# Pool-engine work placed between the indirect scatter and gather DMAs of the expert dispatch, with a scratch buffer for it

A Trainium2 kernel in raw Bass, reviewed for correctness before it was run.

## The reference

~~~python
import numpy as np
import jax
import jax.numpy as jnp
def _softmax(x, axis=-1):
    return jax.nn.softmax(x, axis=axis)
def _gelu(x):
    return jax.nn.gelu(x, approximate=True)
def _silu(x):
    return jax.nn.silu(x)
def _sigmoid(x):
    return jax.nn.sigmoid(x)
def _layernorm(x, axis=-1, eps=1e-05):
    m = jnp.mean(x, axis=axis, keepdims=True)
    v = jnp.var(x, axis=axis, keepdims=True)
    return (x - m) / jnp.sqrt(v + eps)
def _scatter_add(tgt, idx, src, axis=0):
    return tgt.at[idx].add(src)
def _segment_sum(src, seg, n):
    return jax.ops.segment_sum(src, seg, n)
kernel_name = 'mk_macaron_d1_jaxref_r8_ffa20f'
def setup_inputs(seed: int=0):
    np.random.seed(seed)
    _w = jnp.asarray
    def _L0_attn_setup():
        import jax, jax.numpy as jnp
        import numpy as np
        B, S, E, H = (2, 256, 128, 16)
        D = E // H
        key = jax.random.key(seed)
        ks = jax.random.split(key, 8)
        hidden_states = jax.random.normal(ks[0], (B, S, E), dtype=jnp.float32)
        Wq = jax.random.normal(ks[1], (E, E), dtype=jnp.float32) * 0.02
        Wk = jax.random.normal(ks[2], (E, E), dtype=jnp.float32) * 0.02
        Wv = jax.random.normal(ks[3], (E, E), dtype=jnp.float32) * 0.02
        bq = jnp.zeros((E,), jnp.float32)
        bk = jnp.zeros((E,), jnp.float32)
        bv = jnp.zeros((E,), jnp.float32)
        eye = jnp.eye(E, dtype=jnp.float32)
        Wfq = eye + jax.random.normal(ks[4], (E, E), dtype=jnp.float32) * 0.02
        Wfk = eye + jax.random.normal(ks[5], (E, E), dtype=jnp.float32) * 0.02
        bfq = jnp.zeros((E,), jnp.float32)
        bfk = jnp.zeros((E,), jnp.float32)
        return dict(hidden_states=hidden_states, Wq=Wq, bq=bq, Wk=Wk, bk=bk, Wv=Wv, bv=bv, Wfq=Wfq, bfq=bfq, Wfk=Wfk, bfk=bfk)
    _L0_attn_in = _L0_attn_setup()
    def _L0_ffn_setup():
        import jax, jax.numpy as jnp
        import numpy as np
        E = 32
        K = 4
        H = 128
        F = 128
        LIMIT = 7.0
        ALPHA = 1.702
        EPS = 1e-05
        def _rmsnorm(x, scale):
            t = x * jax.lax.rsqrt(jnp.mean(x * x, axis=-1, keepdims=True) + EPS)
            return t * scale
        def _swiglu(h):
            glu = jnp.minimum(h[..., ::2], LIMIT)
            lin = jnp.clip(h[..., 1::2], -LIMIT, LIMIT)
            return glu * jax.nn.sigmoid(ALPHA * glu) * (lin + 1.0)
        key = jax.random.key(seed)
        ks = jax.random.split(key, 8)
        B, S = (1, 128)
        x = jax.random.normal(ks[0], (B, S, H), dtype=jnp.float32)
        norm_scale = jnp.ones((H,), dtype=jnp.float32)
        gate_w = jax.random.normal(ks[1], (E, H), dtype=jnp.float32) * 0.02
        gate_b = jnp.zeros((E,), dtype=jnp.float32)
        w1 = jax.random.normal(ks[2], (E, 2 * F, H), dtype=jnp.float32) * 0.02
        b1 = jnp.zeros((E, 2 * F), dtype=jnp.float32)
        w2 = jax.random.normal(ks[3], (E, H, F), dtype=jnp.float32) * 0.02
        b2 = jnp.zeros((E, H), dtype=jnp.float32)
        return {'x': x, 'norm_scale': norm_scale, 'gate_w': gate_w, 'gate_b': gate_b, 'w1': w1, 'b1': b1, 'w2': w2, 'b2': b2}
    _L0_ffn_in = _L0_ffn_setup()
    _d = {'L0_attn_hidden_states': _L0_attn_in['hidden_states'], 'L0_attn_Wq': _L0_attn_in['Wq'], 'L0_attn_bq': _L0_attn_in['bq'], 'L0_attn_Wk': _L0_attn_in['Wk'], 'L0_attn_bk': _L0_attn_in['bk'], 'L0_attn_Wv': _L0_attn_in['Wv'], 'L0_attn_bv': _L0_attn_in['bv'], 'L0_attn_Wfq': _L0_attn_in['Wfq'], 'L0_attn_bfq': _L0_attn_in['bfq'], 'L0_attn_Wfk': _L0_attn_in['Wfk'], 'L0_attn_bfk': _L0_attn_in['bfk'], 'L0_ffn_norm_scale': _L0_ffn_in['norm_scale'], 'L0_ffn_gate_w': _L0_ffn_in['gate_w'], 'L0_ffn_gate_b': _L0_ffn_in['gate_b'], 'L0_ffn_w1': _L0_ffn_in['w1'], 'L0_ffn_b1': _L0_ffn_in['b1'], 'L0_ffn_w2': _L0_ffn_in['w2'], 'L0_ffn_b2': _L0_ffn_in['b2']}
    _x0 = _d['L0_attn_hidden_states']
    _d['L0_attn_hidden_states'] = jax.random.normal(jax.random.fold_in(jax.random.key(seed), 1), (16, 256, 128), dtype=_x0.dtype)
    del _x0
    return _d
def reference(L0_attn_hidden_states, L0_attn_Wq, L0_attn_bq, L0_attn_Wk, L0_attn_bk, L0_attn_Wv, L0_attn_bv, L0_attn_Wfq, L0_attn_bfq, L0_attn_Wfk, L0_attn_bfk, L0_ffn_norm_scale, L0_ffn_gate_w, L0_ffn_gate_b, L0_ffn_w1, L0_ffn_b1, L0_ffn_w2, L0_ffn_b2):
    def _L0_attn_ref(hidden_states, Wq, bq, Wk, bk, Wv, bv, Wfq, bfq, Wfk, bfk):
        import jax, jax.numpy as jnp
        import numpy as np
        B, S, E, H = (2, 256, 128, 16)
        D = E // H
        b, s, e = hidden_states.shape
        d = e // H
        q = jax.nn.softmax((hidden_states @ Wq.T + bq) @ Wfq.T + bfq, axis=-1)
        k = jax.nn.softmax((hidden_states @ Wk.T + bk) @ Wfk.T + bfk, axis=-1)
        v = hidden_states @ Wv.T + bv
        split = lambda t: t.reshape(b, s, H, d).transpose(0, 2, 1, 3)
        q, k, v = (split(q), split(k), split(v))
        scores = jnp.einsum('bhsd,bhtd->bhst', q, k)
        probs = scores / jnp.sum(scores, axis=-1, keepdims=True)
        ctx = jnp.einsum('bhst,bhtd->bhsd', probs, v)
        return ctx.transpose(0, 2, 1, 3).reshape(b, s, e)
    def _L0_ffn_ref(x, norm_scale, gate_w, gate_b, w1, b1, w2, b2):
        import jax, jax.numpy as jnp
        import numpy as np
        E = 32
        K = 4
        H = 128
        F = 128
        LIMIT = 7.0
        ALPHA = 1.702
        EPS = 1e-05
        def _rmsnorm(x, scale):
            t = x * jax.lax.rsqrt(jnp.mean(x * x, axis=-1, keepdims=True) + EPS)
            return t * scale
        def _swiglu(h):
            glu = jnp.minimum(h[..., ::2], LIMIT)
            lin = jnp.clip(h[..., 1::2], -LIMIT, LIMIT)
            return glu * jax.nn.sigmoid(ALPHA * glu) * (lin + 1.0)
        B, S, _ = x.shape
        t = _rmsnorm(x, norm_scale)
        g = t @ gate_w.T + gate_b
        tf = t.reshape(-1, H)
        gf = g.reshape(-1, E)
        T = tf.shape[0]
        vals, idx = jax.lax.top_k(gf, K)
        w = jax.nn.softmax(vals, axis=-1)
        combine = jnp.zeros((T, E), dtype=tf.dtype).at[jnp.arange(T)[:, None], idx].add(w)
        h1 = jnp.einsum('th,efh->tef', tf, w1) + b1
        h = _swiglu(h1)
        hw = h * combine[:, :, None]
        out = jnp.einsum('tef,ehf->th', hw, w2) + combine @ b2
        return x + out.reshape(B, S, H)
    x = L0_attn_hidden_states
    x = x + 0.5 * _L0_ffn_ref(_layernorm(x, axis=-1), L0_ffn_norm_scale, L0_ffn_gate_w, L0_ffn_gate_b, L0_ffn_w1, L0_ffn_b1, L0_ffn_w2, L0_ffn_b2)
    x = x + _L0_attn_ref(_layernorm(x, axis=-1), L0_attn_Wq, L0_attn_bq, L0_attn_Wk, L0_attn_bk, L0_attn_Wv, L0_attn_bv, L0_attn_Wfq, L0_attn_bfq, L0_attn_Wfk, L0_attn_bfk)
    x = x + 0.5 * _L0_ffn_ref(_layernorm(x, axis=-1), L0_ffn_norm_scale, L0_ffn_gate_w, L0_ffn_gate_b, L0_ffn_w1, L0_ffn_b1, L0_ffn_w2, L0_ffn_b2)
    return x
_drawn_inputs = setup_inputs
def setup_inputs(seed=0):
    import zlib
    import numpy as np
    out = dict(_drawn_inputs(seed))
    spreads = {'L0_attn_bq': (0.0, 0.1),
     'L0_attn_bk': (0.0, 0.1),
     'L0_attn_bv': (0.0, 0.1),
     'L0_attn_bfq': (0.0, 0.1),
     'L0_attn_bfk': (0.0, 0.1),
     'L0_ffn_norm_scale': (1.0, 0.2),
     'L0_ffn_gate_b': (0.0, 0.1),
     'L0_ffn_b1': (0.0, 0.1),
     'L0_ffn_b2': (0.0, 0.1)}
    factors = {}
    for name, (base, spread) in spreads.items():
        noise = np.random.default_rng([zlib.crc32(name.encode()), seed]).standard_normal(out[name].shape)
        drawn = base * np.exp(spread * noise) if base else spread * noise
        out[name] = jnp.asarray(drawn.astype(out[name].dtype))
    for name, factor in factors.items():
        out[name] = (out[name] * factor).astype(out[name].dtype)
    return out
~~~

## The kernel before

This version passed the check below.

Parts that the change does not touch are left out, as marked.

~~~python
from contextlib import ExitStack
import concourse.bass as bass
from concourse import mybir
P = 128
H = 128
NTOK = 4096
NTILE = NTOK // P
NCHUNK = 2
CT = NTILE // NCHUNK
NE = 32
TOPK = 4
PAIRS = CT * TOPK
GT = 4
EW = 3 * H
ST = -(-(CT * TOPK + NE - 1) // (2 * GT)) * 2 * GT
NG = ST // GT
GW = GT * H
SLOTS = ST * P
NB = CT // 2
NHEAD = 16
HD = H // NHEAD
EPS = 1e-5
LIMIT = 7.0
NPHASE = 2 * NCHUNK
NRG = CT // GT
CG = 4
NCG = CT // CG
KVW = H + NHEAD
NGF = NCHUNK * NG
COMB_A = NGF - CT
COMB_B = 2
CTB = CT * 5 // 8
STORE_LAG = 5
ALU = mybir.AluOpType
ACT = mybir.ActivationFunctionType
F32 = mybir.dt.float32
BF16 = mybir.dt.bfloat16
I32 = mybir.dt.int32
U32 = mybir.dt.uint32
X_AXIS = mybir.AxisListType.X
def sweep(eng, lead, n, tail, body, cut=None, late=None, steps=2):
    for k in range(lead):
        body(k, k % 2, k // 2)
    for first, stop, run in ((lead, cut or n, body), (cut or n, n, late)):
        if first < stop:
            assert (stop - first) % steps == 0 and first % 2 == 0
            with eng.Fori(0, (stop - first) // steps) as i:
                for j in range(steps):
                    run(i * steps + (first + j), j % 2, i * (steps // 2) + (first + j) // 2)
    for k in range(n, n + tail):
        (late or body)(k, k % 2, k // 2)
def live(k, lag, n):
    return not isinstance(k, int) or 0 <= k - lag < n
def wait_count(eng, sem, count):
    if not isinstance(count, int) or count > 0:
        eng.wait_ge(sem, count)
def build(nc, x, wq, bq, wk, bk, wvT, bv, wfqT, bfq, wfkT, bfk,
          nscale, gwT, gate_b, w12T, b1, b2, out, xs, ys):
    with ExitStack() as ctx:
        def sb(name, shape, dt=F32):
            return ctx.enter_context(nc.sbuf_tensor(name, shape, dt))
        def sem(name):
            return ctx.enter_context(nc.semaphore(name))
        X = sb("X", [P, NTILE * H])
        U = sb("U", [P, NTILE * H])
        W = sb("W", [P, NE * EW])
        YG = sb("YG", [P, PAIRS, H])
        xrow = sb("xrow", [P, 2, GW])
        xT = sb("xT", [P, 2, GW])
        glulin = sb("glulin", [P, 2, 2, GW])
        glu, lin = glulin[:, 0], glulin[:, 1]
        swish = sb("swish", [P, 2, GW])
        hid = sb("hid", [P, 2, GW])
        hidT = sb("hidT", [P, 2, GW])
        yrow = sb("yrow", [P, 2, GW])
        ident = sb("ident", [P, P])
        centre = sb("centre", [P, P])
        overH = sb("overH", [3, P], BF16)
        before = sb("before", [P, P], BF16)
        ones = sb("ones", [P, P], BF16)
        parts_on = sb("parts_on", [96, P], BF16)
        expert_no = sb("expert_no", [P, NE], BF16)
        slot_no = sb("slot_no", [NE, ST])
        steps128 = sb("steps128", [NE, CT])
        ends = sb("ends", [NE, NE], BF16)
        starts128 = sb("starts128", [NE, NE], BF16)
        headblock = sb("headblock", [P, H])
        headcol = sb("headcol", [P, NHEAD])
        scale_col = sb("scale_col", [P, 1])
        gw = sb("gw", [P, NE])
        gb_f = sb("gb_f", [96, NE])
        gb_r = sb("gb_r", [96, NE])
        gb_p = sb("gb_p", [96, NE], BF16)
        b1_f = sb("b1_f", [96, 2 * H])
        b1_r = sb("b1_r", [96, 2 * H])
        b1_p = sb("b1_p", [96, 2 * H], BF16)
        b1_3 = sb("b1_3", [3, NE * 2 * H], BF16)
        b2_s = sb("b2_s", [P, H])
        wq_s = sb("wq_s", [P, H])
        wk_s = sb("wk_s", [P, H])
        wfq_s = sb("wfq_s", [P, H])
        wfk_s = sb("wfk_s", [P, H])
        bqk_s = sb("bqk_s", [P, 2])
        qkvW = sb("qkvW", [P, 3 * H])
        abias_f = sb("abias_f", [96, 3 * H])
        abias_r = sb("abias_r", [96, 3 * H])
        abias_p = sb("abias_p", [96, 3 * H], BF16)
        st = sb("st", [P, NTILE * 6])
        sum2 = sb("sum2", [P, CT])
        dif = sb("dif", [P, CT])
        var = sb("var", [P, CT])
        vq = sb("vq", [P, 2 * CT])
        rs = sb("rs", [P, 2 * CT])
        nshift = sb("nshift", [P, CT])
        bscale = sb("bscale", [P, CT])
        bshift = sb("bshift", [P, CT])
        tT = xT
        top = sb("top", [P, CT * 8])
        topi = sb("topi", [P, CT * 8], U32)
        chosen = sb("chosen", [P, NCHUNK * PAIRS * NE], BF16)
        place = sb("place", [P, PAIRS * NE])
        mask = sb("mask", [P, CT * NE], BF16)
        counts = sb("counts", [NE, 1])
        over = sb("over", [NE, CT])
        ntiles = sb("ntiles", [NE, 1], BF16)
        span = sb("span", [NE, 1])
        ended = sb("ended", [NE, ST], BF16)
        eid = sb("eid", [1, NCHUNK * ST], I32)
        base = sb("base", [P, NE])
        where = sb("where", [P, CT * NE])
        pos = sb("pos", [P, PAIRS], I32)
        pos_a = sb("pos_a", [P, PAIRS], I32)
        pos_b = sb("pos_b", [P, PAIRS], I32)
        row = sb("row", [P, NCHUNK * PAIRS], I32)
        dlog = sb("dlog", [P, PAIRS])
        elog = sb("elog", [P, PAIRS])
        esum = sb("esum", [P, CT])
        erec = sb("erec", [P, CT])
        wtop = sb("wtop", [P, NCHUNK * PAIRS])
        arow = sb("arow", [P, 2, 2 * H])
        aT = hidT[:, 0].rearrange("p (s n) -> p s n", s=2)
        nmax = sb("nmax", [P, 2, 4])
        esm = swish[:].rearrange("p s (a h) -> p s a h", a=4)
        ssum = sb("ssum", [P, 2, 4])
        vext = sb("vext", [P, 2, 2, H + 2])
        qT = hidT[:, 1].rearrange("p (s n) -> p s n", s=2)
        kvd = sb("kvd", [P, 2, KVW])
        drec = sb("drec", [P, 2, NHEAD])
        ctxs = sb("ctxs", [P, 2, H])
        PS = ctx.enter_context(nc.psum_tensor("PS", [P, 8, 512], F32))
        TP = [PS[:, 0, :], PS[:, 1, :]]
        H1 = [PS[:, 2:4, :].rearrange("p a n -> p (a n)"), PS[:, 4:6, :].rearrange("p a n -> p (a n)")]
        HT = PS[:, 6, :]
        YP = PS[:, 7, :]
        LOG = [PS[:, 2, 0:GT * NE], PS[:, 5, 0:GT * NE]]
        RANK = PS[:, 3, :]
        CNT = PS[0:NE, 4, 0:1]
        SPAN = PS[0:NE, 4, 2:3]
        BASE = PS[:, 4, 4:4 + NE]
        EID = PS[0:1, 4, 64:64 + ST]
        KV = PS[:, 6, 0:H + 2]
        CTX = PS[:, 7, 0:2 * KVW].rearrange("p (a n) -> p a n", a=2)
        x_loaded = [sem(f"x_loaded{g}") for g in range(NRG)]
        x_rest_loaded = sem("x_rest_loaded")
        router_loaded = sem("router_loaded")
        b_loaded = sem("b_loaded")
        attn_loaded = sem("attn_loaded")
        w_loaded = sem("w_loaded")
        zero_ready = sem("zero_ready")
        filled = [sem(f"filled{c}") for c in range(NCHUNK)]
        const_step = sem("const_step")
        chain = sem("chain")
        stats_done = [sem(f"stats_done{c}") for c in range(NCHUNK)]
        var_ready = sem("var_ready")
        std_ready = sem("std_ready")
        norm_ready = sem("norm_ready")
        u_done = sem("u_done")
        u2_done = sem("u2_done")
        res_ready = sem("res_ready")
        base_done = sem("base_done")
        weighted = sem("weighted")
        b2_turned = sem("b2_turned")
        b2_copied = sem("b2_copied")
        b2_done = sem("b2_done")
        b2_added = sem("b2_added")
        uT_done = sem("uT_done")
        tT_done = sem("tT_done")
        logits_done = sem("logits_done")
        top_done = sem("top_done")
        topi_done = sem("topi_done")
        dlog_ready = sem("dlog_ready")
        elog_ready = sem("elog_ready")
        mask_ready = sem("mask_ready")
        counted = sem("counted")
        ntiles_ready = sem("ntiles_ready")
        spans_done = sem("spans_done")
        ended_ready = sem("ended_ready")
        eid_done = sem("eid_done")
        rows_ready = sem("rows_ready")
        route_done = sem("route_done")
        scattered = [sem(f"scattered{c}") for c in range(NCHUNK)]
        xrow_loaded = [sem(f"xrow_loaded{r}") for r in range(2)]
        x_turned = sem("x_turned")
        xT_ready = sem("xT_ready")
        h1_done = sem("h1_done")
        glu_ready = sem("glu_ready")
        lin_ready = sem("lin_ready")
        swish_ready = sem("swish_ready")
        hid_ready = sem("hid_ready")
        hid_turned = sem("hid_turned")
        hidT_ready = sem("hidT_ready")
        y_done = sem("y_done")
        yrow_ready = sem("yrow_ready")
        yrow_stored = [sem(f"yrow_stored{r}") for r in range(2)]
        gathered = [sem(f"gathered{r}") for r in range(2)]
        combined = sem("combined")
        fold_done = sem("fold_done")
        fold_copied = sem("fold_copied")
        bias_ready = sem("bias_ready")
        centre_ready = sem("centre_ready")
        shift_done = sem("shift_done")
        w_ready = sem("w_ready")
        b1_spread = sem("b1_spread")
        arow_ready = sem("arow_ready")
        a_turned = sem("a_turned")
        aT_ready = sem("aT_ready")
        qkv_done = sem("qkv_done")
        nmax_ready = sem("nmax_ready")
        esm_ready = sem("esm_ready")
        v_copied = sem("v_copied")
        q_turned = sem("q_turned")
        qT_ready = sem("qT_ready")
        kv_done = sem("kv_done")
        kvd_ready = sem("kvd_ready")
        ctx_done = sem("ctx_done")
        drec_ready = sem("drec_ready")
        ctxs_ready = sem("ctxs_ready")
        srec_ready = sem("srec_ready")
        attn_done = sem("attn_done")
        based = sem("based")
        out_stored = sem("out_stored")
        x_v = x.rearrange("(c t p) h -> c p t h", c=NCHUNK, p=P)
        out_v = out.rearrange("(g t p) h -> g p t h", t=CG, p=P)
        xs_v = [a.rearrange("(g p q) h -> g p (q h)", p=P, q=GT) for a in xs]
        ys_v = [a.rearrange("(g p q) h -> g p (q h)", p=P, q=GT) for a in ys]
        zero = YG[:, 0:PAIRS // 2, :].rearrange("p a h -> p (a h)")
        ZW = PAIRS // 2 * H
        NZ = SLOTS * H // (P * ZW)
        assert NZ * P * ZW == SLOTS * H
        NROUTER, NB12, NATTN, NW = 3, 3 + TOPK, 7 + 3, 1
        NCONST = 20
        def w1_pair(k):
            return W[:, bass.ds(k * (2 * EW), 2 * EW)].rearrange("p (e n) -> p e n", n=EW)[:, :, 0:2 * H]
        block = ctx.enter_context(nc.Block())
        @block.sync
        def _(sp):
            for g in range(NRG):
                t = slice(g * GT, (g + 1) * GT)
                sp.dma_start(X[:, g * GW:(g + 1) * GW].rearrange("p (t h) -> p t h", h=H), x_v[0][:, t])\
                    .then_inc(x_loaded[g], 16)
            sp.dma_start(scale_col[:], nscale).then_inc(router_loaded, 16)
            sp.dma_start(gw[:], gwT).then_inc(router_loaded, 16)
            sp.dma_start(gb_f[:], gate_b.partition_broadcast(96)).then_inc(router_loaded, 16)
            for r in range(3):
                sp.dma_start(b1_f[NE * r:NE * r + NE, :], b1).then_inc(b_loaded, 16)
            for k in range(TOPK):
                sp.dma_start(b2_s[NE * k:NE * k + NE, :], b2).then_inc(b_loaded, 16)
            sp.wait_ge(zero_ready, 1)
            for c in range(NCHUNK):
                for z in range(NZ):
                    sp.dma_start(xs[c].rearrange("(z p a) h -> z p (a h)", z=NZ, p=P)[z], zero)\
                        .then_inc(filled[c], 16)
                if c == 0:
                    for d in range(1, NCHUNK):
                        sp.dma_start(X[:, d * CT * H:(d + 1) * CT * H].rearrange("p (t h) -> p t h", h=H),
                                     x_v[d]).then_inc(x_rest_loaded, 16)
                    sp.dma_start(W[:], w12T).then_inc(w_loaded, 16)
                    for dst, src in ((wq_s, wq), (wk_s, wk), (wfq_s, wfqT), (wfk_s, wfkT)):
                        sp.dma_start(dst[:], src).then_inc(attn_loaded, 16)
                    sp.dma_start(qkvW[:, 2 * H:3 * H], wvT).then_inc(attn_loaded, 16)
                    sp.dma_start(bqk_s[:, 0:1], bq).then_inc(attn_loaded, 16)
                    sp.dma_start(bqk_s[:, 1:2], bk).then_inc(attn_loaded, 16)
                    for n, src in enumerate((bfq, bfk, bv)):
                        sp.dma_start(abias_f[:, n * H:(n + 1) * H], src.partition_broadcast(96)).then_inc(attn_loaded, 16)
            sp.wait_ge(bias_ready, 2)
            for q in range(3):
                sp.dma_start(b1_3[q:q + 1, :].rearrange("o (e n) -> o e n", n=2 * H), b1_p[NE * q:NE * q + NE, :])\
                    .then_inc(b1_spread, 16)
            def experts(f):
                def load(c, k, r):
                    wait_count(sp, x_turned, k + (f * NGF + c * NG - 1))
                    sp.dma_start(xrow[:, r, :], xs_v[c][bass.ds(k, 1)].rearrange("g p n -> (g p) n"))\
                        .then_inc(xrow_loaded[r], 16)
                def store(c, k, r):
                    sp.wait_ge(yrow_ready, k + (f * NGF + c * NG + 1))
                    sp.dma_start(ys_v[c][bass.ds(k, 1)].rearrange("g p n -> (g p) n"), yrow[:, r, :])\
                        .then_inc(yrow_stored[r], 16)
                lead = STORE_LAG + 1
                for c in range(NCHUNK):
                    sp.wait_ge(scattered[c], 16 * PAIRS * (f + 1))
                    for k in range(lead):
                        load(c, k, k % 2)
                        if k >= STORE_LAG:
                            store(c, k - STORE_LAG, (k - STORE_LAG) % 2)
                        elif c:
                            store(c - 1, NG + k - STORE_LAG, (k - STORE_LAG) % 2)
                    with sp.Fori(0, (NG - lead) // 2) as i:
                        for r in range(2):
                            load(c, i * 2 + (lead + r), r)
                            store(c, i * 2 + (lead + r - STORE_LAG), (r + STORE_LAG) % 2)
                for k in range(NG - STORE_LAG, NG):
                    store(NCHUNK - 1, k, k % 2)
            for f in range(2):
                experts(f)
            for c in range(NCHUNK):
                for g in range(NCG):
                    sp.wait_ge(b2_added, NCHUNK * NRG + c * NRG + (g + 1) * CG // GT)
                    sp.wait_ge(combined, PAIRS * (NCHUNK + c) + CG * TOPK * (g + 1))
                    t = c * CT + g * CG
                    sp.dma_start(out_v[c * NCG + g], X[:, t * H:(t + CG) * H].rearrange("p (t h) -> p t h", h=H))\
                        .then_inc(out_stored, 16)
            sp.wait_ge(out_stored, 16 * NCHUNK * NCG)
        @block.gpsimd
        def _(pool):
            made = [0]
            def step(ins):
                made[0] += 1
                ins.then_inc(const_step, 1)
            g = nc.gpsimd
            step(g.memset(ident[:], 0.0))
            step(g.memset(before[:], 1.0))
            step(g.memset(centre[:], -1.0 / H))
            step(g.memset(overH[:], 1.0 / H))
            step(g.memset(ends[:], 1.0))
            step(g.memset(starts128[:], 128.0))
            step(g.memset(headblock[:], 1.0))
            step(g.memset(headcol[:], 1.0))
            step(g.memset(ones[:], 1.0))
            step(g.iota(expert_no[:], [[1, NE]], base=0, channel_multiplier=0, allow_small_or_imprecise_dtypes=True))
            step(g.iota(slot_no[:], [[1, ST]], base=0, channel_multiplier=0, allow_small_or_imprecise_dtypes=True))
            step(g.iota(steps128[:], [[P, CT]], base=0, channel_multiplier=0, allow_small_or_imprecise_dtypes=True))
            pool.wait_ge(const_step, made[0])
            step(g.affine_select(out=ident[:], in_=ident[:], compare_op=ALU.not_equal, fill=1.0, base=0,
                                 pattern=[[-1, P]], channel_multiplier=1))
            step(g.affine_select(out=before[:], in_=before[:], compare_op=ALU.is_ge, fill=0.0, base=-1,
                                 pattern=[[1, P]], channel_multiplier=-1))
            step(g.affine_select(out=ends[:], in_=ends[:], compare_op=ALU.is_ge, fill=0.0,
                                 base=0, pattern=[[1, NE]], channel_multiplier=-1))
            step(g.affine_select(out=starts128[:], in_=starts128[:], compare_op=ALU.is_ge, fill=0.0,
                                 base=-1, pattern=[[1, NE]], channel_multiplier=-1))
            hb = headblock[:].rearrange("p (b d) -> p b d", d=HD)
            step(g.affine_select(out=hb, in_=hb, compare_op=ALU.is_ge, fill=0.0,
                                 base=0, pattern=[[-HD, NHEAD], [0, HD]], channel_multiplier=1))
            step(g.affine_select(out=headcol[:], in_=headcol[:], compare_op=ALU.is_ge, fill=0.0,
                                 base=0, pattern=[[-HD, NHEAD]], channel_multiplier=1))
            pool.wait_ge(const_step, made[0])
            step(g.affine_select(out=hb, in_=hb, compare_op=ALU.is_ge, fill=0.0,
                                 base=HD - 1, pattern=[[HD, NHEAD], [0, HD]], channel_multiplier=-1))
            step(g.affine_select(out=headcol[:], in_=headcol[:], compare_op=ALU.is_ge, fill=0.0,
                                 base=HD - 1, pattern=[[HD, NHEAD]], channel_multiplier=-1))
            assert made[0] == NCONST
            g.memset(YG[:, 0:PAIRS // 2, :], 0.0).then_inc(zero_ready, 1)
            def scatter(ph):
                c = ph % NCHUNK
                pool.wait_ge(u_done, CT // 2 * (ph + 1))
                pool.wait_ge(u2_done, CT // 2 * (ph + 1))
                pool.wait_ge(rows_ready, CT * ph + GT)
                if ph < NCHUNK:
                    pool.wait_ge(filled[c], 16 * NZ)
                for t in range(CT):
                    if t and t % GT == 0:
                        pool.wait_ge(rows_ready, CT * ph + t + GT)
                    for k in range(TOPK):
                        i = c * PAIRS + t * TOPK + k
                        pool.indirect_dma_start(
                            out=xs[c], out_offset=bass.IndirectOffsetOnAxis(ap=row[:, i:i + 1], axis=0),
                            in_=U[:, (c * CT + t) * H:(c * CT + t + 1) * H], in_offset=None,
                        ).then_inc(scattered[c], 16)
            def gather(ph):
                c = ph % NCHUNK
                for r in range(2):
                    pool.wait_ge(yrow_stored[r], 16 * (NG // 2) * (ph + 1))
                if ph == 0:
                    for d in range(NCHUNK):
                        pool.wait_ge(filled[d], 16 * NZ)
                for t in range(CT):
                    if ph and t % CG == 0:
                        pool.wait_ge(combined, PAIRS * (ph - 1) + TOPK * (t + CG))
                    wait_count(pool, gathered[t % 2], 16 * TOPK * ((ph * CT + t) // 2))
                    for k in range(TOPK):
                        i = c * PAIRS + t * TOPK + k
                        pool.indirect_dma_start(
                            out=YG[:, t * TOPK + k, :], out_offset=None,
                            in_=ys[c], in_offset=bass.IndirectOffsetOnAxis(ap=row[:, i:i + 1], axis=0),
                        ).then_inc(gathered[t % 2], 16)
            for f in range(2):
                for c in range(NCHUNK):
                    scatter(f * NCHUNK + c)
                for c in range(NCHUNK):
                    gather(f * NCHUNK + c)
        @block.scalar
        def _(act):
            a = nc.scalar
            def normalise(n):
                act.wait_ge(var_ready, n + 1)
                a.activation(vq[:], vq[:], ACT.Sqrt).then_inc(std_ready, 1)
            def route(ph, n):
                c = ph % NCHUNK
                normalise(n)
                act.wait_ge(norm_ready, n + 1)
                if ph >= NCHUNK:
                    act.wait_ge(scattered[c], 16 * PAIRS * (ph // NCHUNK))
                def rows(first, stop):
                    for t in range(first, stop):
                        i = (c * CT + t) * H
                        a.activation(U[:, i:i + H], X[:, i:i + H], ACT.Identity, scale=rs[:, CT + t:CT + t + 1],
                                     bias=nshift[:, t:t + 1]).then_inc(u_done, 1)
                rows(0, GT + 2)
                if ph == 0:
                    act.wait_ge(router_loaded, 16 * NROUTER)
                for q in range(NRG):
                    Q = ph * NRG + q
                    act.wait_ge(uT_done, Q + 1)
                    wait_count(act, logits_done, Q - 1)
                    a.activation(tT[:, q % 2, :], TP[q % 2], ACT.Copy, scale=scale_col[:, 0:1]).then_inc(tT_done, 1)
                    if q == 0:
                        rows(GT + 2, CT // 2)
                act.wait_ge(res_ready, ph + 1)
                for t in range(CT):
                    xt = X[:, (c * CT + t) * H:(c * CT + t + 1) * H]
                    if t < CT // 2:
                        act.wait_ge(u_done, CT // 2 * ph + t + 1)
                    else:
                        act.wait_ge(u2_done, CT // 2 * (ph - 1) + t + 1)
                    a.activation(xt, xt, ACT.Identity, scale=bscale[:, t:t + 1], bias=bshift[:, t:t + 1])\
                        .then_inc(base_done, 1)
                act.wait_ge(dlog_ready, ph + 1)
                a.activation(elog[:], dlog[:], ACT.Exp).then_inc(elog_ready, 1)
            def experts(f):
                g0 = f * NGF
                def step(k, r, m):
                    s = 1 - r
                    if live(k, 0, NGF):
                        act.wait_ge(x_turned, k + (g0 + 1))
                        wait_count(act, h1_done, k + (g0 - 1))
                        a.activation(xT[:, r, :], TP[r], ACT.Copy, bias=1.0).then_inc(xT_ready, 1)
                    if live(k, 4, NGF):
                        act.wait_ge(y_done, k + (g0 - 3))
                        wait_count(act, yrow_stored[r], (m + (g0 // 2 - 2)) * 16)
                        a.activation(yrow[:, r, :], YP, ACT.Copy).then_inc(yrow_ready, 1)
                    if live(k, 3, NGF):
                        act.wait_ge(hid_turned, k + (g0 - 2))
                        wait_count(act, y_done, k + (g0 - 4))
                        a.activation(hidT[:, s, :], HT, ACT.Copy).then_inc(hidT_ready, 1)
                    if live(k, 1, NGF):
                        act.wait_ge(glu_ready, k + g0)
                        wait_count(act, hid_ready, k + (g0 - 2))
                        a.activation(swish[:, s, :], glu[:, s, :], ACT.Gelu_apprx_sigmoid).then_inc(swish_ready, 1)
                sweep(act, 8, NGF, 4, step, steps=4)
            def attention(c, n):
                n0 = c * NB
                normalise(n)
                act.wait_ge(norm_ready, n + 1)
                def norm_rows(k, s):
                    wait_count(act, a_turned, k + (n0 - 1))
                    for i in range(2):
                        t = k * 2 + i
                        a.activation(arow[:, s, i * H:(i + 1) * H], X[:, bass.ds((t + c * CT) * H, H)], ACT.Identity,
                                     scale=rs[:, bass.ds(t, 1)], bias=nshift[:, bass.ds(t, 1)]).then_inc(arow_ready, 1)
                def step(k, r, m):
                    s = 1 - r
                    if live(k, -1, NB):
                        norm_rows(k + 1, s)
                    if live(k, 0, NB):
                        act.wait_ge(a_turned, k + (n0 + 1))
                        wait_count(act, qkv_done, k + (n0 - 1))
                        a.activation(aT[:, r, :], PS[:, 0, 0:2 * H], ACT.Copy).then_inc(aT_ready, 1)
                    if live(k, 2, NB):
                        act.wait_ge(q_turned, k + (n0 - 1))
                        wait_count(act, ctx_done, k + (n0 - 3))
                        a.activation(qT[:, r, :], PS[:, 1, 0:2 * H], ACT.Copy).then_inc(qT_ready, 1)
                    if live(k, 1, NB):
                        act.wait_ge(nmax_ready, k + n0)
                        wait_count(act, kv_done, k + (n0 - 2))
                        for i in range(4):
                            a.activation(esm[:, s, i, :], PS[:, 2 + 2 * s + i // 2, (i % 2) * H:(i % 2 + 1) * H], ACT.Exp,
                                         bias=nmax[:, s, i:i + 1], accum_out=ssum[:, s, i:i + 1]).then_inc(esm_ready, 1)
                    if c == 0 and live(k, 1, NB):
                        act.wait_ge(srec_ready, k + n0)
                        for i in range(2):
                            a.activation(vext[:, s, i, 0:H], PS[:, 2 + 2 * s + i, 2 * H:3 * H], ACT.Copy,
                                         scale=vext[:, s, i, H:H + 1]).then_inc(v_copied, 1)
                norm_rows(0, 0)
                sweep(act, 4, NB - 2, 5, step)
            for c in range(NCHUNK):
                route(c, c)
            def shifted_w1(k, r, m):
                act.wait_ge(shift_done, k + 1)
                a.activation(w1_pair(k), PS[:, 2 + r, :].rearrange("p (e n) -> p e n", e=2), ACT.Copy).then_inc(w_ready, 1)
            sweep(act, 0, NE // 2, 0, shifted_w1)
            def add_b2(f):
                for n in range(f * NCHUNK * NRG, (f + 1) * NCHUNK * NRG):
                    act.wait_ge(b2_turned, n + 1)
                    wait_count(act, b2_done, n - 1)
                    a.activation(xT[:, n % 2, :], TP[n % 2], ACT.Copy).then_inc(b2_copied, 1)
            add_b2(0)
            experts(0)
            for c in range(NCHUNK):
                attention(c, NCHUNK + 2 * c)
                route(NCHUNK + c, NCHUNK + 2 * c + 1)
            experts(1)
            add_b2(1)
        @block.vector
        def _(dve):
            v = nc.vector
            linked = [0]
            def link(ins):
                linked[0] += 1
                ins.then_inc(chain, 1)
                dve.wait_ge(chain, linked[0])
            def stats(t, c):
                v.bn_stats(st[:, bass.ds(t * 6, 6)], X[:, bass.ds(t * H, H)]).then_inc(stats_done[c], 1)
            def normalise(c, done, n, rows):
                dve.wait_ge(stats_done[c], CT * done)
                s6 = st[:, c * CT * 6:(c + 1) * CT * 6].rearrange("p (t s) -> p s t", s=6)
                linked[0] += 2
                v.tensor_tensor(sum2[:], s6[:, 1, :], s6[:, 4, :], ALU.add).then_inc(chain, 1)
                v.tensor_tensor(dif[:], s6[:, 1, :], s6[:, 4, :], ALU.subtract).then_inc(chain, 1)
                link(v.tensor_tensor(var[:], s6[:, 2, :], s6[:, 5, :], ALU.add))
                link(v.scalar_tensor_tensor(dif[:], dif[:], 0.25, dif[:], ALU.mult, ALU.mult))
                link(v.scalar_tensor_tensor(var[:], var[:], 1.0 / H, dif[:], ALU.mult, ALU.add))
                link(v.tensor_scalar(vq[:, 0:CT], var[:], EPS, None, ALU.add))
                v.scalar_tensor_tensor(vq[:, CT:2 * CT], vq[:, 0:CT], EPS, var[:], ALU.mult, ALU.add)\
                    .then_inc(var_ready, 1)
                dve.wait_ge(std_ready, n + 1)
                link(v.reciprocal(rs[:], vq[:]))
                v.scalar_tensor_tensor(nshift[:], sum2[:], -0.5, rs[:, rows], ALU.mult, ALU.mult)\
                    .then_inc(norm_ready, 1)
            def route(ph, n, between=None):
                c = ph % NCHUNK
                normalise(c, 1 if ph < NCHUNK else 3, n, slice(CT, 2 * CT))
                link(v.tensor_scalar(bscale[:], rs[:, 0:CT], 0.5, 1.0, ALU.mult, ALU.add))
                v.scalar_tensor_tensor(bshift[:], sum2[:], -0.25, rs[:, 0:CT], ALU.mult, ALU.mult).then_inc(res_ready, 1)
                dve.wait_ge(norm_ready, n + 1)
                if ph >= NCHUNK:
                    dve.wait_ge(scattered[c], 16 * PAIRS * (ph // NCHUNK))
                for t in range(CT // 2, CT):
                    i = (c * CT + t) * H
                    v.tensor_scalar(U[:, i:i + H], X[:, i:i + H], rs[:, CT + t:CT + t + 1], nshift[:, t:t + 1],
                                    ALU.mult, ALU.add).then_inc(u2_done, 1)
                if between:
                    between()
                if ph == 0:
                    dve.wait_ge(router_loaded, 16 * NROUTER)
                    split(gb_f, gb_r, gb_p)
                    dve.wait_ge(const_step, NCONST)
                for q in range(NRG):
                    Q = ph * NRG + q
                    tiles = range(q * GT, (q + 1) * GT)
                    dve.wait_ge(logits_done, Q + 1)
                    for t in tiles:
                        lg = LOG[q % 2][:, (t - q * GT) * NE:(t - q * GT + 1) * NE]
                        v.max(top[:, t * 8:t * 8 + 8], lg).then_inc(top_done, 1)
                    for t in tiles:
                        dve.wait_ge(top_done, CT * ph + t + 1)
                        lg = LOG[q % 2][:, (t - q * GT) * NE:(t - q * GT + 1) * NE]
                        v.max_index(topi[:, t * 8:t * 8 + 8], top[:, t * 8:t * 8 + 8], lg)\
                            .then_inc(topi_done, 1)
                    dve.wait_ge(topi_done, CT * ph + (q + 1) * GT)
                    ti = topi[:, q * GT * 8:(q + 1) * GT * 8].rearrange("p (t k o) -> p t k o", k=8, o=1)[:, :, 0:TOPK]
                    ch = chosen[:, (c * CT + q * GT) * TOPK * NE:(c * CT + (q + 1) * GT) * TOPK * NE]
                    link(v.tensor_tensor(ch.rearrange("p (t k e) -> p t k e", k=TOPK, e=NE),
                                         expert_no[:].rearrange("p (a o e) -> p a o e", a=1, o=1)
                                         .broadcast_to([P, GT, TOPK, NE]),
                                         ti.broadcast_to([P, GT, TOPK, NE]), ALU.is_equal))
                    with nc.allow_low_precision(reason="sums of at most one 1"):
# ... lines 577 to 837 left out
            add_b2(1)
            combine(NPHASE - 1, 0, CT)
        @block.tensor
        def _(pe):
# ... lines 842 to 1029 left out
def kernel(L0_attn_hidden_states, L0_attn_Wq, L0_attn_bq, L0_attn_Wk, L0_attn_bk, L0_attn_Wv, L0_attn_bv,
# ... lines 1031 to 1053 left out
    for name, a in laid:
        a = np.ascontiguousarray(a)
        arrays["in_" + name] = a
        args.append(nc.dram_tensor("in_" + name, a.shape, mybir.dt.from_np(a.dtype), kind="ExternalInput").ap())
    out = nc.dram_tensor("out", (NTOK, H), F32, kind="ExternalOutput").ap()
    xs = [nc.dram_tensor(f"xs{c}", (SLOTS, H), F32, kind="Internal").ap() for c in range(NCHUNK)]
    ys = [nc.dram_tensor(f"ys{c}", (SLOTS, H), F32, kind="Internal").ap() for c in range(NCHUNK)]
# ... lines 1061 to 1064 left out
~~~

## The change

The Pool engine issues long runs of indirect DMAs: 64 per scatter phase and 64 per gather phase. The change puts a short memset of a scratch tile `spread` after each one, so that descriptor generation is spaced out and the loads and stores on the SP queue get a more even share of the DMA engines. The last gather, which has no later expert work to overlap with, keeps its full issue rate. No data that feeds the result is touched.

~~~diff
--- before.py
+++ after.py
@@ -146,8 +146,9 @@
         qT = hidT[:, 1].rearrange("p (s n) -> p s n", s=2)
         kvd = sb("kvd", [P, 2, KVW])
         drec = sb("drec", [P, 2, NHEAD])
         ctxs = sb("ctxs", [P, 2, H])
+        spread = sb("spread", [P, 2 * H])
         PS = ctx.enter_context(nc.psum_tensor("PS", [P, 8, 512], F32))
         TP = [PS[:, 0, :], PS[:, 1, :]]
         H1 = [PS[:, 2:4, :].rearrange("p a n -> p (a n)"), PS[:, 4:6, :].rearrange("p a n -> p (a n)")]
         HT = PS[:, 6, :]
@@ -375,8 +376,9 @@
                         pool.indirect_dma_start(
                             out=xs[c], out_offset=bass.IndirectOffsetOnAxis(ap=row[:, i:i + 1], axis=0),
                             in_=U[:, (c * CT + t) * H:(c * CT + t + 1) * H], in_offset=None,
                         ).then_inc(scattered[c], 16)
+                        g.memset(spread[:], 0.0)
             def gather(ph):
                 c = ph % NCHUNK
                 for r in range(2):
                     pool.wait_ge(yrow_stored[r], 16 * (NG // 2) * (ph + 1))
@@ -392,8 +394,10 @@
                         pool.indirect_dma_start(
                             out=YG[:, t * TOPK + k, :], out_offset=None,
                             in_=ys[c], in_offset=bass.IndirectOffsetOnAxis(ap=row[:, i:i + 1], axis=0),
                         ).then_inc(gathered[t % 2], 16)
+                        if ph < NPHASE - 1:
+                            g.memset(spread[:], 0.0)
             for f in range(2):
                 for c in range(NCHUNK):
                     scatter(f * NCHUNK + c)
                 for c in range(NCHUNK):
~~~

## The check

The check is the build for the chip, then a run in the instruction-level simulator with its race detector on. The run must end, and the outputs must be finite and agree with the reference within bounds. The ways it can end:

A. it passes
B. a data race: two accesses to the same memory (SBUF, PSUM or DRAM) that nothing orders, a PSUM bank conflict among them
C. a semaphore race: a wait that different increments can meet, or an increment or clear that is not ordered with a wait and can change what the wait sees
D. deadlock or hang: instructions wait on each other for ever, whether the build finds the cycle, the simulator stops, or the run times out
E. NaN or inf turns up in an output or on the way
F. wrong values: finite, but they differ from the reference by more than the check allows
G. a read of memory that was never written or still holds another tile's data, or an access out of bounds
H. the build refuses the kernel: no space, an operand or instruction that the hardware rules do not allow, or a check of the builder such as low-precision accumulation
I. the chip stops the program with an error

## The review, before the run

**SBUF space.** This is the first thing that could refuse the build.
- With CT=16, PAIRS=64 and ST=96, the large tiles per partition are X and U 32768, W 49152 and YG 32768 bytes.
- The six [P,2,512] tiles take 24576 and `glulin` 8192. `b1_3` takes 16384, and `chosen` and `place` 16384 together. The subtotal is 180224.
- The remaining tiles, rounded to 32 bytes, add about 29950, so the version before stood near 210176.
- `spread = sb("spread", [P, 2 * H])` adds 1024, giving about 211200.
- The Trainium skill's SBUF page gives about 208 KiB usable on trn2, which is 212992. Around 1.8 KB remains. It fits, but only coarse padding of the many small tiles would have to be wrong to lose that.

**`spread` against itself.** This place deserves the least trust.
- Up to 64·4 memsets in the scatters and 64·3 in the gathers write the same bytes. None has a `then_inc` or a wait between them.
- All are on Pool. Nothing reads `spread`, so there is no read-after-write and no write-after-read, only write-after-write on one engine.
- Every memset covers the same 128 partitions, so Pool core k always rewrites its own partitions 16k to 16k+15.
- The skill's GPSIMD page describes the Pool hazard as an instruction reading partitions that a different core wrote in the preceding one. That pattern does not occur here.
- Each core takes its instructions in order and all of them write 0.0. A detector that demanded a semaphore for any same-engine overwrite would still object. The visible code neither proves nor excludes that, because its other overwrites are ordered through semaphores.

**`spread` against other engines and DMAs.** It is a separate allocation with no alias. The scatter reads `U` and `row` and writes `xs[c]`. The gather reads `ys[c]` and `row` and writes `YG`. None overlaps `spread`.

**Semaphore counts.** The new memsets increment nothing.
- `const_step` stays at NCONST=20, because the memsets do not go through `step`, so `assert made[0] == NCONST` holds.
- `scattered[c]` still gains 16·64 per phase, matching `16 * PAIRS * (f + 1)`.
- `gathered[t % 2]` still gains 16·4 per tile, matching `16 * TOPK * ((ph * CT + t) // 2)`.
- In `.then_inc(scattered[c], 16)` followed by `g.memset(...)`, the increment remains attached to the DMA.

**Deadlock.** The memsets wait on nothing and Pool's program order of waits is unchanged. They only delay later issues. Waits on `rows_ready`, `filled`, `yrow_stored` and `combined` are in the same order as before, so no new cycle exists. About 450 short memsets do not threaten a time limit.

**Timing exposing an older race.**
- Slower scatters move `scattered` later. SP's `sp.wait_ge(scattered[c], ...)` and ACT's and DVE's waits before rewriting `U` all require full counts.
- Slower gathers move `gathered` later. Pool's per-parity wait requires all earlier tiles of that parity.
- Reuse of YG by `ph >= 1` is held by `combined` at `PAIRS * (ph - 1) + TOPK * (t + CG)`.
- Ordering therefore comes from counts, not from speed.

**Shared port.** Pool memsets can contend with DVE instructions in a 2-port mode. The effect is blocking for one instruction, so it is a cost and not a fault.

**Operand rules.** A float32 memset on Pool into SBUF has the same form as the existing `g.memset(YG[:, 0:PAIRS // 2, :], 0.0)`. No PSUM operand is involved.

**Python scope.** `g = nc.gpsimd` is bound in the Pool function before `scatter` and `gather` are called, and neither rebinds it. `spread` is bound in `build`. `NPHASE - 1` is 3, so the guard skips only the last gather.

**Numerics and uninitialised reads.** No value that reaches `out` changes. `spread` is written and never read.

Chances: A 80%, B 11%, C 1%, D 2%, E 0.5%, F 1%, G 0.5%, H 3.5%, I 0.5%.

Forecast: A

## The result

The version failed with a data race.

~~~text
RaceCondition: Single-core race (core 0)
WRITE(spread) without proper synchronization with prior op WRITE(spread) which is Pool instruction #28, but this WRITE is only synchronized with Pool instructions through #26.
Prior Instruction I-438 :  PL Memset out=[dt.float32@spread_set:[[256, 128], [1, 256]]] mode=Const constant=0 
Current Instruction I-442 :  PL Memset out=[dt.float32@spread_set:[[256, 128], [1, 256]]] mode=Const constant=0 
~~~

## The repair

A later version passed the same check. Against the failing version:

~~~diff
--- before.py
+++ after.py
@@ -234,18 +234,19 @@
         kv_done = sem("kv_done")
         kvd_ready = sem("kvd_ready")
         ctx_done = sem("ctx_done")
         drec_ready = sem("drec_ready")
         ctxs_ready = sem("ctxs_ready")
         srec_ready = sem("srec_ready")
         attn_done = sem("attn_done")
         based = sem("based")
         out_stored = sem("out_stored")
+        rested = sem("rested")
         x_v = x.rearrange("(c t p) h -> c p t h", c=NCHUNK, p=P)
         out_v = out.rearrange("(g t p) h -> g p t h", t=CG, p=P)
         xs_v = [a.rearrange("(g p q) h -> g p (q h)", p=P, q=GT) for a in xs]
         ys_v = [a.rearrange("(g p q) h -> g p (q h)", p=P, q=GT) for a in ys]
         zero = YG[:, 0:PAIRS // 2, :].rearrange("p a h -> p (a h)")
         ZW = PAIRS // 2 * H
         NZ = SLOTS * H // (P * ZW)
         assert NZ * P * ZW == SLOTS * H
         NROUTER, NB12, NATTN, NW = 3, 3 + TOPK, 7 + 3, 1
@@ -355,54 +356,59 @@
             step(g.affine_select(out=headcol[:], in_=headcol[:], compare_op=ALU.is_ge, fill=0.0,
                                  base=0, pattern=[[-HD, NHEAD]], channel_multiplier=1))
             pool.wait_ge(const_step, made[0])
             step(g.affine_select(out=hb, in_=hb, compare_op=ALU.is_ge, fill=0.0,
                                  base=HD - 1, pattern=[[HD, NHEAD], [0, HD]], channel_multiplier=-1))
             step(g.affine_select(out=headcol[:], in_=headcol[:], compare_op=ALU.is_ge, fill=0.0,
                                  base=HD - 1, pattern=[[HD, NHEAD]], channel_multiplier=-1))
             assert made[0] == NCONST
             g.memset(YG[:, 0:PAIRS // 2, :], 0.0).then_inc(zero_ready, 1)
+            rests = [0]
+            def rest():
+                wait_count(pool, rested, rests[0])
+                rests[0] += 1
+                g.memset(spread[:], 0.0).then_inc(rested, 1)
             def scatter(ph):
                 c = ph % NCHUNK
                 pool.wait_ge(u_done, CT // 2 * (ph + 1))
                 pool.wait_ge(u2_done, CT // 2 * (ph + 1))
                 pool.wait_ge(rows_ready, CT * ph + GT)
                 if ph < NCHUNK:
                     pool.wait_ge(filled[c], 16 * NZ)
                 for t in range(CT):
                     if t and t % GT == 0:
                         pool.wait_ge(rows_ready, CT * ph + t + GT)
                     for k in range(TOPK):
                         i = c * PAIRS + t * TOPK + k
                         pool.indirect_dma_start(
                             out=xs[c], out_offset=bass.IndirectOffsetOnAxis(ap=row[:, i:i + 1], axis=0),
                             in_=U[:, (c * CT + t) * H:(c * CT + t + 1) * H], in_offset=None,
                         ).then_inc(scattered[c], 16)
-                        g.memset(spread[:], 0.0)
+                        rest()
             def gather(ph):
                 c = ph % NCHUNK
                 for r in range(2):
                     pool.wait_ge(yrow_stored[r], 16 * (NG // 2) * (ph + 1))
                 if ph == 0:
                     for d in range(NCHUNK):
                         pool.wait_ge(filled[d], 16 * NZ)
                 for t in range(CT):
                     if ph and t % CG == 0:
                         pool.wait_ge(combined, PAIRS * (ph - 1) + TOPK * (t + CG))
                     wait_count(pool, gathered[t % 2], 16 * TOPK * ((ph * CT + t) // 2))
                     for k in range(TOPK):
                         i = c * PAIRS + t * TOPK + k
                         pool.indirect_dma_start(
                             out=YG[:, t * TOPK + k, :], out_offset=None,
                             in_=ys[c], in_offset=bass.IndirectOffsetOnAxis(ap=row[:, i:i + 1], axis=0),
                         ).then_inc(gathered[t % 2], 16)
                         if ph < NPHASE - 1:
-                            g.memset(spread[:], 0.0)
+                            rest()
             for f in range(2):
                 for c in range(NCHUNK):
                     scatter(f * NCHUNK + c)
                 for c in range(NCHUNK):
                     gather(f * NCHUNK + c)
         @block.scalar
         def _(act):
             a = nc.scalar
             def normalise(n):
~~~

## Which parts matter

Each of these was run through the same check:

- only the part of the repair at lines 243 to 243 (from `x_v = x.rearrange("(c t p) h -> c p t h", c=NCHUNK, p=P)`) of the failing version: failed with a data race, as before
- the repair without its part at lines 380 to 380 (from `g.memset(spread[:], 0.0)`) of the failing version: failed with a data race, as before
- the repair without its part at lines 399 to 399 (from `g.memset(spread[:], 0.0)`) of the failing version: failed with a data race, as before

## Why

The fault is the pair of added lines `g.memset(spread[:], 0.0)`, one in `scatter` and one in `gather`. Each writes all of `spread`. None carries a `then_inc`, and no wait between one memset and the next shows that the first has completed.

Take `scatter(0)` with `t = 0`. Pool issues the DMA for `k = 0`, the memset, the DMA for `k = 1`, then the memset again. The second memset overwrites the whole of the first one's output. The waits on `u_done`, `u2_done`, `rows_ready` and `filled[c]` all stand before the loop, and the next, `pool.wait_ge(rows_ready, CT * ph + t + GT)`, comes only at `t = 4`. Even that one counts increments of the Vector engine, which has waited on nothing that a memset signals, so it says nothing about the memsets.

The message states this: `this WRITE is only synchronized with Pool instructions through #26`, while the prior write of `spread` is `Pool instruction #28`. Both instructions are printed as `PL Memset` over the same `[[256, 128], [1, 256]]` pattern. The detector does not accept Pool's program order as ordering between two writes. It wants a chain of semaphores, or an explicit drain, that shows the first has completed.

The code shows where such chains exist. Pool waits on `const_step` for its own earlier steps. `pool.wait_ge(filled[c], 16 * NZ)` covers the YG memset, because SP passes `zero_ready` before it issues the fills. A memset that increments nothing puts no completion of its own on such a chain. The reuse of `U` and `YG`, traced in the review, gets its ordering from waits on a consumer's semaphore. `spread` has no reader, so nothing supplies that.

The repair defines `rest()`. It calls `wait_count(pool, rested, rests[0])`, then issues the memset with `.then_inc(rested, 1)`. The count skips the wait at 0. After that, memset n+1 waits for n completions, so each overwrite starts after the previous one has finished. There are 4·64 memsets in the scatters and 3·64 in the gathers, 448 in all, so the last wait is for 447. Pool is the only engine that increments `rested` and the only one that waits on it. A wait can therefore be met only by memsets already issued, and it adds no cycle.

The runs of parts divide the repair as follows:
- Declaring the semaphore alone changes nothing: the race remains.
- Leaving out the replacement in `scatter` keeps the race, and so does leaving out the one in `gather`. So neither site could be left as it was.
- The helper is needed because both sites call it. No run isolates its wait from its increment.

This is a real ordering, not a way of hiding the accesses from the detector. What it protects carries no information, since every memset writes 0.0 and nothing reads `spread`. Removing the memsets gives back the version before, which passed. Giving neighbouring ones separate tiles with ordered reuse would be another route (not run).

The indirect DMAs, their semaphores, the `ph < NPHASE - 1` guard and the size of `spread` have nothing to do with the fault, and the repair leaves them alone.

The evidence does not settle which loop trips I-438 and I-442 belong to, or which instruction is #26, because how Pool instructions are numbered is not shown. It also does not show which pair was reported in the partial runs.

## On a chip

Nothing shown suggests harm on a chip: by the code, every write stores 0.0 and no instruction reads `spread`, so the result is the same in any order. The Trainium skill's GPSIMD reference warns that consecutive Pool instructions are no barrier between cores, but its hazard is a read of partitions that another core wrote, which does not occur here. Only the checker objects, as far as the evidence goes.

## The review in hindsight

The review found the exact place: "None has a `then_inc` or a wait between them." That holds within a tile, and the waits at tile boundaries do not count memsets. It marked it as deserving the least trust, gave B 11%, and still forecast A.

Its next statement was true as well: "so there is no read-after-write and no write-after-read, only write-after-write on one engine." What went wrong is the weight given to the argument that each Pool core rewrites its own partitions with zeros. That answers whether the chip would compute wrong data. The check asks whether anything orders two writes to the same bytes.

The review also said the code "neither proves nor excludes" a detector that objects to same-engine overwrites. The printed code leaned clearly one way. Pool waits for its own `const_step` between a memset and the `affine_select` over the same tile, and again between the two selects on `headblock`. The Vector engine's `link` waits on its own `chain` after an instruction. The Scalar engine waits on its own `u_done` before rewriting `X`. These pairs include a read, so they are not proof for a pure overwrite, but in none of them does the kernel rely on program order within an engine. Asking which semaphore proves the previous memset complete would have returned none, and that should have decided the letter.

Nothing in the result contradicts the counts, the deadlock analysis or the space estimate: the build went through, and the repaired version passed with the old counts and the same tile.

## What to carry to other kernels

When a change adds a dummy, pacing or scratch write inside a loop on an engine other than TensorE, treat its target like any other buffer: name the semaphore or the explicit drain that shows the previous write complete before the next one. Being on one engine, writing the same value and having no reader did not satisfy the race detector here. A buffer without a reader has no consumer whose release would order its reuse, so here the writer had to make sure of its own completions, by a wait or an explicit drain, and it had to do so at every site that writes the buffer.
